# A change to a kernel

A Trainium2 kernel in raw Bass. Each change is traced through the code before it is run; then its result is given, and at the end why.

## The inputs

The reference program's inputs, by name, type and shape:

~~~text
x: float32 [4, 512, 128]
ctx_1024: float32 [4, 32, 128]
mask_Bx1xSxS2_ik1: int32 [4, 1, 512, 32]
g_xattn: float32 [4]
g_ffn: float32 [4]
L0_xattn_Wq: float32 [128, 128]
L0_xattn_bq: float32 [128]
L0_xattn_Wk: float32 [128, 128]
L0_xattn_bk: float32 [128]
L0_xattn_Wv: float32 [128, 128]
L0_xattn_bv: float32 [128]
L0_xattn_Wo: float32 [128, 128]
L0_xattn_bo: float32 [128]
L0_ffn_ln_scale: float32 [128]
L0_ffn_ln_bias: float32 [128]
L0_ffn_gate_w: float32 [8, 128]
L0_ffn_Wg: float32 [8, 128, 256]
L0_ffn_Wu: float32 [8, 128, 256]
L0_ffn_Wd: float32 [8, 256, 128]
L0_ffn_sWg: float32 [128, 256]
L0_ffn_sWu: float32 [128, 256]
L0_ffn_sWd: float32 [256, 128]
L1_xattn_ln1_g: float32 [128]
L1_xattn_ln1_b: float32 [128]
L1_xattn_ln2_g: float32 [128]
L1_xattn_ln2_b: float32 [128]
L1_xattn_Wq: float32 [128, 128]
L1_xattn_Wk: float32 [128, 128]
L1_xattn_Wv: float32 [128, 128]
L1_xattn_Wfc: float32 [128, 128]
L1_ffn_router_w: float32 [128, 8]
L1_ffn_w1: float32 [8, 128, 512]
L1_ffn_w2: float32 [8, 512, 128]
L1_ffn_bias: float32 [1, 1, 128]
L2_xattn_Wv: float32 [8, 8]
L2_xattn_Wk: float32 [8, 8]
L2_xattn_Wq: float32 [8, 8]
L2_xattn_Wout: float32 [128, 128]
L2_xattn_bout: float32 [128]
L2_ffn_router_w: float32 [8, 128]
L2_ffn_expert_bias: float32 [8]
L2_ffn_w1: float32 [8, 256, 128]
L2_ffn_w3: float32 [8, 256, 128]
L2_ffn_w2: float32 [8, 128, 256]
L2_ffn_sw1: float32 [2, 256, 128]
L2_ffn_sw3: float32 [2, 256, 128]
L2_ffn_sw2: float32 [2, 128, 256]
L3_xattn_Wq: float32 [128, 128]
L3_xattn_bq: float32 [128]
L3_xattn_Wv: float32 [128, 128]
L3_xattn_bv: float32 [128]
L3_ffn_Wr: float32 [128, 8]
L3_ffn_W1: float32 [8, 128, 512]
L3_ffn_b1: float32 [8, 512]
L3_ffn_W2: float32 [8, 512, 128]
L3_ffn_b2: float32 [8, 128]
~~~

## The kernel

This version passes the check below. Parts that the changes do not touch are left out, as marked.

~~~python
import concourse.bass as bass
from concourse import mybir
from contextlib import ExitStack
F32 = mybir.dt.float32
BF16 = mybir.dt.bfloat16
I32 = mybir.dt.int32
U32 = mybir.dt.uint32
ALU = mybir.AluOpType
ACT = mybir.ActivationFunctionType
AX = mybir.AxisListType
P = 128
B, S, D, KEYS = 4, 512, 128, 32
TOK = B * S
NTILE = TOK // P
NG = B
GT = S // P
HEADS, HD = 16, 8
HC = P // KEYS
NC = HEADS // HC
VW = HC * HD + HC
E = 8
EPS = 1e-5
LAYERS = 4
TOPK = [2, 2, 2, 1]
WIDE = 512
FC = [2, 4, 2, 4]
CAP = TOK // E
SEG = 2 * E
REGION = TOK + P
ROW = P + 1
NOWHERE = 2 * TOK
TILES = [(k * TOK + E * (P - 1)) // P for k in TOPK]
TILES[1] = SEG * CAP // P
MAXT = max(TILES)
RING = 4
TURN = 2 * RING
HEAD = RING + 2
def flamingo(nc, x_d, ctx_d, mask_d, cols_d, rows_d, attnw_d, small_d, w1_d, w2_d, b1_d, b2_d, out_d):
    ctx = ExitStack()
    with ctx:
        def sb(name, shape, dt=F32):
            return ctx.enter_context(nc.sbuf_tensor(name, shape, dt))
        def sem(name):
            return ctx.enter_context(nc.semaphore(name))
        x = sb("x", [P, NTILE, D])
        ctx_sb = sb("ctx_sb", [P, D])
        ctxn = sb("ctxn", [P, D])
        ctxT = sb("ctxT", [P, P])
        ctxTn = sb("ctxTn", [P, P])
        ctxR = sb("ctxR", [P, 2, B, HC, KEYS])
        cols = sb("cols", [P, 10 + 4 * E])
        rows = sb("rows", [P, 5 * P + 8 + 8])
        attnw = sb("attnw", [P, 11, P])
# ... lines 54 to 77 left out
        stat = sb("stat", [P, 2 * GT, 6])
        mv = sb("mv", [P, 2 * GT, 2])
        rstd = sb("rstd", [P, 2 * GT])
# ... lines 81 to 84 left out
        router0 = sb("router0", [P, E])
# ... lines 86 to 131 left out
        ident = sb("ident", [P, P])
        headmask = sb("headmask", [P, HEADS])
        chunkmask = sb("chunkmask", [P, HC])
        before = sb("before", [P, P], BF16)
# ... lines 136 to 148 left out
        bank = [ctx.enter_context(nc.psum_tensor(f"bank{i}", [P, 512], F32)) for i in range(8)]
        slots = nc.dram_tensor("slots", [E * REGION, ROW], F32, kind="Internal").ap()
        slots1 = nc.dram_tensor("slots1", [SEG * CAP, ROW], F32, kind="Internal").ap()
        result = nc.dram_tensor("result", [2 * TOK, D], F32, kind="Internal").ap()
        C = {n: cols[:, i:i + 1] for i, n in enumerate(
            ["bq0", "bk0", "ln1_g", "ln1_b", "ln2_g", "ln2_b", "ffn_g", "ffn_b", "bq3", "bv3"])}
        router = [cols[:, 10 + E * l:10 + E * (l + 1)] for l in range(LAYERS)]
        R = {n: i * P for i, n in enumerate(["bv0", "bo0", "bo2", "bv3", "ffn1"])}
        ebias = rows[:, 5 * P:5 * P + E]
        gates = rows[:, 5 * P + E:5 * P + E + 8]
        WQ = [attnw[:, 0, :], attnw[:, 4, :], blockw[:, 0, :], attnw[:, 9, :]]
        WK = [attnw[:, 1, :], attnw[:, 5, :], blockw[:, 1, :], attnw[:, 10, :]]
        WV = [attnw[:, 2, :], attnw[:, 6, :], blockw[:, 2, :], attnw[:, 10, :]]
        WO = [attnw[:, 3, :], attnw[:, 7, :], attnw[:, 8, :], None]
        SCALE = [HD ** -0.5, HD ** -0.5, D ** -0.5, 1.0]
        ld_ctx = sem("ld_ctx")
        ld_x = sem("ld_x")
        ld_more_x = sem("ld_more_x")
        ld_small = sem("ld_small")
# ... lines 168 to 186 left out
        Z = {n: sem(n) for n in names}
# ... lines 188 to 193 left out
        def grown(per_layer, l):
            return sum(per_layer[:l])
        PRE = [TILES[0], 0, TILES[2], 0]
        STAGED = [TILES[0], 0, TILES[2], TILES[3]]
        def tile_base(l, counts=TILES):
            return grown(counts, l)
        def ring_base(l, q, n=RING):
            return 16 * sum(len(range(q, TILES[i], n)) for i in range(l))
        def g_at(l, g):
            return l * NG + g
        def n_at(l, n):
            return l * NTILE + n
        PERIOD = [4, 4, 4, 3]
        AT = [dict(combine=-8, stats=-8, scale=-7, tokens=-6, context=-5, queries=-3.5, stats_r=7, scale_r=7,
                   tokens_r=10, logits=10, pick=11, ranks=12, scatter=12,
                   place=13, next_context=18),
              dict(combine=-9, stats=-7.5, scale=-7, tokens=-4, queries=-3, stats_r=7,
                   scale_r=8, tokens_r=10, logits=10, pick=11, ranks=11, scatter=11, place=12, next_context=18),
              dict(combine=-9, stats=-7, scale=-6, tokens=-5, queries=-4, stats_r=7, scale_r=8, tokens_r=9,
                   logits=10, pick=11, ranks=12, scatter=12, place=13, next_context=20),
              dict(combine=-11.5, stats=-11.5, scale=-6, tokens=-5, queries=-5, stats_r=4, scale_r=5, tokens_r=7,
                   logits=8, pick=9, ranks=9, place=10, scatter=11)]
        BANK_R = [(1, 1, 1), (1, 1, 1), (1, 1, 1), (1, 3, 5)]
        GROUPS = range(NG)
        NSH = [1, 0, 2, 0]
        FIRST_PART = [20, 0, 24, 0]
        AHEAD = [2, 0, 2, 0]
        LATE_AT = [[-10] * 5 + [-9], [], [-12] * 4 + [-11] * 3 + [-6, -5, -4], []]
        def parts_of(l, groups):
            parts = []
            for g in groups:
                parts += [(g, i) for i in range(2 * NSH[l])]
                if g > groups[0]:
                    parts.insert(len(parts) - 2 * NSH[l] + 1, (g - 1, 2 * NSH[l]))
            return parts + [(groups[-1], 2 * NSH[l])] if len(groups) else parts
        def shared_parts(l):
            return parts_of(l, range(AHEAD[l])) if NSH[l] else []
        def late_parts(l):
            return parts_of(l, range(AHEAD[l], NG)) if NSH[l] else []
        def shared_slot(l, g):
            return 2 * (g % 2) if NSH[l] == 1 else 0
        def last_step(l):
            return int(max(AT[l]["place"], AT[l]["scatter"] + 3) + 0.5) + PERIOD[l] * (NG - 1)
        def walk(l, tile, pieces, part=None):
            for s in range(int(min(AT[l].values())) - 1, last_step(l) + 1):
                for now in (s - 0.5, s):
                    if now == s:
                        tile(l, s)
                    for distance, groups, piece in pieces:
                        g, rest = divmod(now - distance, PERIOD[l])
                        if rest == 0 and g in groups:
                            piece(l, int(g))
                if part is not None and l and NSH[l - 1]:
                    for at, (g, i) in zip(LATE_AT[l - 1], late_parts(l - 1)):
                        if at == s:
                            part(l - 1, g, i)
                if part is not None and FIRST_PART[l] <= s < FIRST_PART[l] + len(shared_parts(l)):
                    part(l, *shared_parts(l)[s - FIRST_PART[l]])
        def rest_of_parts(l, part, between=None):
            rest = shared_parts(l)[max(0, last_step(l) + 1 - FIRST_PART[l]):]
            for g, i in rest[:1]:
                part(l, g, i)
            if between is not None:
                between(l)
            for g, i in rest[1:]:
                part(l, g, i)
        def numbers(engine, table, start, n, top):
            return nc.values_load_multi_w_load_instructions(
                table[0:1, bass.ds(start, n) if not isinstance(start, int) else slice(start, start + n)],
                engines=[engine], min_val=0, max_val=top,
                skip_runtime_bounds_check_because="the table's entries are clamped when it is made")[1]
        def steps(tiles, step, engine=None):
            e = {}
            for s in range(tiles + 2):
                if s < tiles and engine is not None:
                    e[s] = s // RING if engine[1] == 1 else numbers(engine[0], tab_e, s, 1, E - 1)[0]
                step(s, e)
                e.pop(s - 2, None)
        block = ctx.enter_context(nc.Block())
        @block.sync
        def _(sp):
            x_rows = x_d.rearrange("(t p) d -> p t d", p=P)
            sp.dma_start(ctx_sb[:], ctx_d).then_inc(ld_ctx, 16)
            sp.dma_start(x[:, 0:GT], x_rows[:, 0:GT]).then_inc(ld_x, 16)
            sp.dma_start(cols[:], cols_d).then_inc(ld_small, 16)
            sp.dma_start(attnw[:, 0:4], attnw_d[:, 0:4]).then_inc(ld_small, 16)
            sp.dma_start(rows[:], rows_d.to_broadcast([P, 5 * P + 16])).then_inc(ld_small, 16)
            sp.dma_start(x[:, GT:], x_rows[:, GT:]).then_inc(ld_more_x, 16)
            sp.dma_start(mask_i, mask_d).then_inc(ld_mask, 16)
            sp.dma_start(attnw[:, 4:], attnw_d[:, 4:]).then_inc(ld_attn, 16)
            sp.dma_start(w1[0][:], w1_d[0]).then_inc(ld_w[0], 16)
            sp.dma_start(w2[0][:, 0:(E + 1) * 2], w2_d[0]).then_inc(ld_w[0], 16)
            sp.wait_ge(const, 1)
            sp.dma_start(slots1.rearrange("(t p) d -> p t d", p=P),
                         zeros[:].unsqueeze(1).to_broadcast([P, SEG * CAP // P, ROW])).then_inc(zero_done, 16)
            for h in range(HEADS):
                sp.dma_start(small[h * HD:(h + 1) * HD], small_d).then_inc(ld_heads, 16)
# ... lines 291 to 293 left out
            for l in range(LAYERS):
# ... lines 295 to 306 left out
                def load(s, r):
                    q = s % RING
                    if s >= RING:
                        sp.wait_ge(Z["t_x"], s + (base - RING + 1))
                        sp.wait_ge(Z["t_id"], s + (base - RING + 1))
                    sp.dma_start(xg[:, q, :], src[bass.ds(r, P), :]).then_inc(filled[q], 16)
                def starts(first, n):
                    if l == 1:
                        return [(first + i) * P for i in range(n)]
                    return numbers(mybir.EngineType.SP, tab_r, first, n, E * REGION - P)
# ... lines 317 to 331 left out
                if l == 1:
                    sp.dma_start(b1[:], b1_d).then_inc(ld_w[3], 16)
                    sp.dma_start(b2, b2_d.to_broadcast([P, E * D])).then_inc(ld_w[3], 16)
            for g in range(NG):
                sp.wait_ge(Z["x_done"], g + 1)
# ... lines 337 to 340 left out
        def _(pool):
# ... lines 342 to 383 left out
            def own(instruction):
                selfs[0] += 1
                instruction.then_inc(Z["p_self"], 1)
                pool.wait_ge(Z["p_self"], selfs[0])
            def roots(lo, hi, done, twice=False):
                pool.tensor_scalar(shift[:, lo:hi], mv[:, lo:hi, 0], -1.0, None, ALU.mult)
                if twice:
                    own(pool.tensor_scalar(rstd[:, lo:hi], mv[:, lo:hi, 1], 1 + EPS, EPS * EPS, ALU.mult, ALU.add))
                else:
                    own(pool.tensor_scalar(rstd[:, lo:hi], mv[:, lo:hi, 1], EPS, None, ALU.add))
                own(pool.tensor_tensor(rstd[:, lo:hi], rstd[:, lo:hi], minus_half[:, lo:hi], ALU.pow))
                pool.tensor_tensor(shift[:, lo:hi], shift[:, lo:hi], rstd[:, lo:hi],
                                   ALU.mult).then_inc(done, 1)
            def root(l, g):
                pool.wait_ge(Z["a_stat"], g_at(l, g) + 1)
                if g_at(l, g):
                    pool.wait_ge(Z["a_sc"], g_at(l, g))
                roots(0, GT, Z["a_root"], twice=l == 1)
# ... lines 402 to 414 left out
            def scatter_rows(k, half):
                def scatter(l, g):
                    if k >= TOPK[l]:
                        return
                    pool.wait_ge(Z["r_pos"], g_at(l, g) + 1)
                    if k == 1:
                        pool.wait_ge(Z["r_rows"], g_at(l, g) + 1)
                    if l == 1 and g == 0 and k == half == 0:
                        pool.wait_ge(zero_done, 16)
                    for t in range(g * GT + half * GT // 2, g * GT + (half + 1) * GT // 2):
                        pool.indirect_dma_start(
                            out=(slots1 if l == 1 else slots)[:, :],
                            out_offset=bass.IndirectOffsetOnAxis(ap=pos[:, t, k:k + 1], axis=0),
                            in_=pay[:, k, t, :], in_offset=None,
                            bounds_check=(SEG * CAP if l == 1 else E * REGION) - 1, oob_is_err=False).then_inc(scat[l], 16)
                return scatter
            def context(l, g):
                pool.wait_ge(Z["c_stat"], 1)
                roots(GT, GT + 1, Z["c_root"])
            for l in range(LAYERS):
                at = AT[l]
                walk(l, lambda l, s: None, [
                    (at["stats"], GROUPS, root),
                    (at["context"] if l == 0 else 0, (0,) if l == 0 else (), context),
                    (at["stats_r"], GROUPS, root_routed),
                    *[(at["scatter"] + 2 * k + half, GROUPS, scatter_rows(k, half))
                      for k in range(TOPK[l]) for half in range(2)]])
                base = tile_base(l)
                for s in range(TILES[l]):
                    pool.wait_ge(Z["t_ysb"], s + (base + 1))
# ... lines 445 to 451 left out
        def _(pe):
            pe.wait_ge(const, 2)
            def context(l, g=0):
                src = ctxTn if l == 1 else ctxT
                out = bank[5]
                if l == 0:
                    pe.wait_ge(ld_ctx, 16)
                    pe.transpose(out[:, 0:P], ctx_sb[:], ident[:])
                    pe.wait_ge(Z["c_norm"], 1)
                    pe.transpose(out[:, P:2 * P], ctxn[:], ident[:]).then_inc(Z["c_t"], 1)
                    pe.wait_ge(Z["c_T"], 1)
                    pe.wait_ge(ld_small, 16 * 3)
                    pe.matmul(out[:, 3 * P:3 * P + E], C["ffn_b"].to_broadcast([P, P]), router[0], start=True, stop=True)
                if l == 1:
                    pe.wait_ge(ld_attn, 16)
                if l == 2:
                    pe.wait_ge(blk_done, 1)
                pe.matmul(out[:, 0:P], WK[l], src[:], start=True, stop=True).then_inc(Z["c_k"], 1)
                if l < 3:
                    for b in range(B):
                        keys = ctxR[:, 1 if l == 1 else 0, b].rearrange("p j k -> p (j k)")
                        last = pe.matmul(bank[6][:, b * P:(b + 1) * P], keys, WV[l], start=True, stop=l != 0)
                        if l == 0:
                            last = pe.matmul(bank[6][:, b * P:(b + 1) * P], ones[:],
                                             rows[0:1, R["bv0"]:R["bv0"] + P], start=False, stop=True)
                else:
                    for b in range(B):
                        pe.matmul(bank[6][0:KEYS, b * P:(b + 1) * P], src[:, b * KEYS:(b + 1) * KEYS], WV[l],
                                  start=True, stop=False)
                        last = pe.matmul(bank[6][0:KEYS, b * P:(b + 1) * P], ones[:, 0:KEYS],
                                         rows[0:1, R["bv3"]:R["bv3"] + P], start=False, stop=True)
                last.then_inc(Z["c_v"], 1)
            def next_context(l, g):
                context(l + 1)
            def transpose_tokens(l, g):
                pe.wait_ge(Z["a_sc"], g_at(l, g) + 1)
                for t in range(GT):
                    last = pe.transpose(bank[0][:, t * P:(t + 1) * P], xn[:, t, :], ident[:])
                last.then_inc(Z["a_xt"], 1)
            def queries(l, g):
                pe.wait_ge(Z["a_xT"], g_at(l, g) + 1)
                if l == g == 0:
                    pe.wait_ge(ld_small, 16 * 3)
                pe.matmul(bank[0][:], WQ[l], xT[:], start=True, stop=True).then_inc(Z["a_q"], 1)
            def tile(l, s):
# ... lines 497 to 542 left out
                if 0 <= s - 2 < NTILE:
                    n, N = s - 2, n_at(l, s - 2)
                    pe.wait_ge(Z["a_o"], N + 1)
                    if N >= 1:
                        pe.wait_ge(Z["a_oT"], N)
                    pe.transpose(bank[5][:, 0:P], o[:, n % 2, :], ident[:]).then_inc(Z["a_ot"], 1)
            def scores3(l, g):
                pe.wait_ge(Z["a_qT"], g_at(l, g) + 1)
                pe.wait_ge(Z["a_sub"], n_at(3, g))
                if g == 0:
                    pe.wait_ge(Z["s_x"], 2 * NG)
                for t in range(GT):
                    last = pe.matmul(bank[2][:, t * KEYS:(t + 1) * KEYS], qT[:, g % 2, t * P:(t + 1) * P],
                                     kT[:, g * KEYS:(g + 1) * KEYS], start=True, stop=True)
                last.then_inc(Z["a_s"], 1)
            def transpose3(l, g):
                pe.wait_ge(Z["a_o"], n_at(3, g) + 1)
                pe.wait_ge(Z["a_pT"], n_at(3, g))
                for t in range(GT):
                    last = pe.transpose(bank[4][0:KEYS, t * P:(t + 1) * P], prob[:, 0, t, :], ident[:])
                last.then_inc(Z["a_pt"], 1)
            def values3(l, g):
                pe.wait_ge(Z["a_pT"], n_at(3, g) + 1)
                pe.wait_ge(Z["a_x"], n_at(3, g))
                for t in range(GT):
                    last = pe.matmul(bank[6][:, t * P:(t + 1) * P], probT[0:KEYS, 0, t, :], v3[:, g, :],
                                     start=True, stop=True)
                last.then_inc(Z["a_pr"], 1)
            def transpose_routed(l, g):
                pe.wait_ge(Z["r_sc"], g_at(l, g) + 1)
                if g_at(l, g) and (l < 3 or g == 0):
                    pe.wait_ge(Z["r_pos"], g_at(l, g))
                elif l == 3:
                    pe.wait_ge(Z["r_xT"], g_at(l, g))
                for t in range(GT):
                    last = pe.transpose(bank[1][:, t * P:(t + 1) * P], pay[:, 0, g * GT + t, 0:D], ident[:])
                last.then_inc(Z["r_xt"], 1)
            def logits(l, g):
                pe.wait_ge(Z["r_xT"], g_at(l, g) + 1)
                if l == 3 and g:
                    pe.wait_ge(Z["r_pick"], g_at(l, g))
                src = xfT[:, g * S:(g + 1) * S]
                w = router[l] if l else router0[:]
                for t in range(GT):
                    last = pe.matmul(bank[BANK_R[l][1]][:, t * E:(t + 1) * E], src[:, t * P:(t + 1) * P], w,
                                     start=True, stop=True)
                last.then_inc(Z["r_lg"], 1)
# ... lines 590 to 594 left out
                def add(out, w, counts, n, start=False, stop=False):
                    if l == 1:
                        return pe.matmul(out, w[:], counts.to_broadcast([P, n, 2, E]), start=start, stop=stop)
                    for k in range(TOPK[l]):
                        last = pe.matmul(out, w[:], counts[:, :, k:k + 1, :].to_broadcast([P, n, 2, E]),
                                         start=start and k == 0, stop=stop and k == TOPK[l] - 1)
                    return last
# ... lines 602 to 614 left out
            def spread_tables(l):
                if l == 1:
                    return
                n = TILES[l]
                pe.wait_ge(Z["m_diag"], max(1, l))
                pe.matmul(bank[BANK_R[l][2]][:, 0:3 * n].rearrange("p (i n) -> p i n", i=3), onesb[:],
                          diagonals[:, :, 0:n], start=True, stop=True).then_inc(Z["m_row"], 1)
# ... lines 622 to 648 left out
            def experts(l):
# ... lines 650 to 654 left out
                def transpose_x(k):
                    q = k % RING
                    pe.wait_ge(filled[q], 16 * (k // RING + 1) + ring_base(l, q))
                    pe.transpose(bank[k % 2][:, 0:P], xg[:, q, 0:D], ident[:]).then_inc(Z["t_x"], 1)
                def first(k, e):
                    p = k % 2
                    pe.wait_ge(Z["t_xT"], k + (base + 1))
                    if l != 1:
                        pe.wait_ge(Z["t_w"], k + (sbase + 1))
                    weights = w1f[:, e * WIDE:(e + 1) * WIDE] if l == 1 else wide[:, p]
                    for c in range(WIDE // P):
                        last = pe.matmul(bank[2 + p][:, c * P:(c + 1) * P], weights[:, c * P:(c + 1) * P], xgT[:, p, :],
                                         start=True, stop=True)
                    last.then_inc(Z["t_h"], 1)
                def second(k, e):
                    pe.wait_ge(Z["t_hid"], k + (base + 1))
                    if l == 1 and k == 0:
                        pe.wait_ge(Z["c_blk"], l + 2)
                    if k >= 2:
                        pe.wait_ge(Z["t_ysb"], k + (base - 1))
                    for c in range(nf):
                        last = pe.matmul(bank[6 + k % 2][:, 0:D], hid[:, k % 2, c * P:(c + 1) * P],
                                         w2f[:, bass.ds(e * (nf * D) + c * D, D)], start=c == 0, stop=c == nf - 1)
                    last.then_inc(Z["t_y"], 1)
                n = TILES[l]
                def step(k, e):
                    if k < n:
                        transpose_x(k)
                    if 0 <= k - 1 < n:
                        first(k - 1, e[k - 1])
                    if 0 <= k - 2 < n:
                        second(k - 2, e[k - 2])
                steps(n, step, (mybir.EngineType.PE, l))
            for l in range(LAYERS):
                three = GROUPS if l == 3 else ()
                at = AT[l]
                walk(l, tile, [
                    (at["context"] if l == 0 else 0, (0,) if l == 0 else (), context),
                    (at["next_context"] if l < 3 else 0, (0,) if l < 3 else (), next_context),
                    (at["tokens"], GROUPS, transpose_tokens),
                    (at["queries"], GROUPS, queries),
                    (0, three, scores3), (2, three, transpose3), (3, three, values3),
                    (at["tokens_r"], GROUPS, transpose_routed),
                    (at["logits"], GROUPS, logits),
# ... lines 699 to 704 left out
        def _(act):
            act.wait_ge(const, 1)
            def preload(function):
                act.activation(unused[:], zeros[:, 0:1], function)
                act.drain()
            def context(l, g=0):
                src = bank[5]
                if l == 0:
                    act.wait_ge(ld_small, 16 * 3)
                    act.activation(tg[:], gates, ACT.Tanh).then_inc(tg_done, 1)
                    preload(ACT.Exp)
                    act.wait_ge(Z["c_t"], 1)
                    act.copy(ctxT[:], src[:, 0:P])
                    act.activation(ctxTn[:], src[:, P:2 * P], ACT.Identity, bias=C["ln1_b"],
                                       scale=C["ln1_g"])
                    act.drain()
                    for i, keys in enumerate((ctxT, ctxTn)):
                        for b in range(B):
                            last = act.copy(ctxR[:, i, b], keys[:, b * KEYS:(b + 1) * KEYS].unsqueeze(1)
                                            .to_broadcast([P, HC, KEYS]))
                    last.then_inc(Z["c_T"], 1)
                act.wait_ge(Z["c_k"], l + 1)
                if l in (0, 3):
                    act.activation(kT[:], src[:, 0:P], ACT.Identity,
                                   bias=C["bk0" if l == 0 else "bv3"]).then_inc(Z["c_kT"], 1)
                else:
                    act.copy(kT[:], src[:, 0:P]).then_inc(Z["c_kT"], 1)
            def next_context(l, g):
                context(l + 1)
            def scale(dst, src, lo, done):
                for t in range(GT):
                    last = act.activation(dst(t), src(t), ACT.Identity, bias=shift[:, lo + t:lo + t + 1],
                                          scale=rstd[:, lo + t:lo + t + 1])
                last.then_inc(done, 1)
            def scale_tokens(l, g):
                act.wait_ge(Z["a_root"], g_at(l, g) + 1)
                if g_at(l, g):
                    act.wait_ge(Z["a_xt"], g_at(l, g))
                scale(lambda t: xn[:, t, :], lambda t: x[:, g * GT + t, :], 0, Z["a_sc"])
            def scale_routed(l, g):
                act.wait_ge(Z["r_root"], g_at(l, g) + 1)
                scale(lambda t: pay[:, 0, g * GT + t, 0:D], lambda t: x[:, g * GT + t, :], GT, Z["r_sc"])
            def copy_tokens(l, g):
                act.wait_ge(Z["a_xt"], g_at(l, g) + 1)
                if g_at(l, g):
                    act.wait_ge(Z["a_q"], g_at(l, g))
                if l == 1:
                    act.activation(xT[:], bank[0][:], ACT.Identity, bias=C["ln2_b"], scale=C["ln2_g"]).then_inc(Z["a_xT"], 1)
                else:
                    act.copy(xT[:], bank[0][:]).then_inc(Z["a_xT"], 1)
            def copy_queries(l, g):
                act.wait_ge(Z["a_q"], g_at(l, g) + 1)
                if l in (0, 3):
                    act.activation(qT[:, g % 2], bank[0][:], ACT.Identity,
                                   bias=C["bq0" if l == 0 else "bq3"]).then_inc(Z["a_qT"], 1)
                else:
                    act.copy(qT[:, g % 2], bank[0][:]).then_inc(Z["a_qT"], 1)
            def tile(l, s):
                if l == 3:
                    return
                if 0 <= s - 1 < NTILE:
                    n, N = s - 1, n_at(l, s - 1)
                    act.wait_ge(Z["a_pt"], N + 1)
                    if N >= 2:
                        act.wait_ge(Z["a_pv"], N - 1)
                    act.copy(probT[:, n % 2].rearrange("p c n -> p (c n)"), bank[4][:]).then_inc(Z["a_pT"], 1)
                if 0 <= s < NTILE:
                    act.wait_ge(Z["a_sub"], n_at(l, s) + 1)
                    act.activation(prob[:, s % 2], prob[:, s % 2], ACT.Exp, scale=SCALE[l]).then_inc(Z["a_exp"], 1)
                if 0 <= s - 2 < NTILE:
                    n, N = s - 2, n_at(l, s - 2)
                    act.wait_ge(Z["a_ot"], N + 1)
                    if N >= 2:
                        act.wait_ge(Z["a_pr"], N - 1)
                    act.copy(oT[:, n % 2, :], bank[5][:, 0:P]).then_inc(Z["a_oT"], 1)
            def exp3(l, g):
                act.wait_ge(Z["a_sub"], n_at(3, g) + 1)
                act.activation(prob[:, 0, 0:GT, :], prob[:, 0, 0:GT, :], ACT.Exp).then_inc(Z["a_exp"], 1)
            def copy3(l, g):
                act.wait_ge(Z["a_pt"], n_at(3, g) + 1)
                act.wait_ge(Z["a_pr"], n_at(3, g))
                act.copy(probT[0:KEYS, 0].rearrange("p t n -> p (t n)"), bank[4][0:KEYS, :]).then_inc(Z["a_pT"], 1)
            def copy_routed(l, g):
                act.wait_ge(Z["r_xt"], g_at(l, g) + 1)
                act.copy(xfT[:, g * S:(g + 1) * S], bank[1][:]).then_inc(Z["r_xT"], 1)
                if TOPK[l] == 2:
                    act.wait_ge(Z["r_sc"], g_at(l, g) + 1)
                    act.copy(pay[:, 1, g * GT:(g + 1) * GT, 0:D],
                             pay[:, 0, g * GT:(g + 1) * GT, 0:D]).then_inc(Z["r_rows"], 1)
            def exp_logits(l):
                act.wait_ge(Z["r_top"], l + 1)
                act.activation(ex[:], ex[:], ACT.Exp).then_inc(Z["r_ex"], 1)
            def shared(l, g, i):
                if i < 2 * NSH[l]:
                    n, c = 2 * (NG * grown(NSH, l) + NSH[l] * g) + i, i % 2
                    act.wait_ge(Z["s_h"], n + 1)
                    if n >= 2:
                        act.wait_ge(Z["s_act"], n - 1)
                    act.activation(gat[:, c, :], bank[2 + c][:], ACT.Silu).then_inc(Z["s_gate"], 1)
                elif (g, i) == late_parts(l)[-1]:
                    preload(ACT.Exp)
            def experts(l):
                base = tile_base(l)
                nf = FC[l]
                def copy_x(k):
                    act.wait_ge(Z["t_x"], k + (base + 1))
                    act.copy(xgT[:, k % 2, :], bank[k % 2][:, 0:P]).then_inc(Z["t_xT"], 1)
                def function(k, e):
                    p = k % 2
# ... lines 814 to 822 left out
                    for c in range(nf):
                        last = act.activation(hid[:, p, c * P:(c + 1) * P], bank[2 + p][:, c * P:(c + 1) * P], ACT.Gelu,
                                              bias=b1[:, bass.ds(e * nf + c, 1)])
                    last.then_inc(Z["t_hid"], 1)
                n = TILES[l]
                def step(k, e):
                    if k < n:
                        copy_x(k)
                    if 0 <= k - 1 < n:
                        function(k - 1, e.get(k - 1))
                steps(n, step, (mybir.EngineType.Activation, l) if l == 3 else None)
            for l in range(LAYERS):
                three = GROUPS if l == 3 else ()
                at = AT[l]
                walk(l, tile, [
                    (at["context"] if l == 0 else 0, (0,) if l == 0 else (), context),
                    (at["next_context"] if l < 3 else 0, (0,) if l < 3 else (), next_context),
                    (at["scale"], GROUPS, scale_tokens),
                    (at["tokens"], GROUPS, copy_tokens),
                    (at["queries"], GROUPS, copy_queries),
                    (0, three, exp3), (2, three, copy3),
                    (at["scale_r"], GROUPS, scale_routed),
                    (at["tokens_r"], GROUPS, copy_routed)], shared)
                exp_logits(l)
                if l in (1, 3):
                    preload(ACT.Gelu_apprx_tanh if l == 1 else ACT.Gelu)
                rest_of_parts(l, shared)
                if l == 3:
# ... lines 851 to 856 left out
        def _(dve):
            dve.wait_ge(const, 2)
            def statistics(g, lo, done):
                dve.drain()
                for t in range(GT):
                    dve.bn_stats(stat[:, lo + t, :], x[:, g * GT + t, :])
                dve.drain()
                for t in range(GT):
                    last = dve.bn_aggr(mv[:, lo + t, :], stat[:, lo + t, :])
                last.then_inc(done, 1)
            def stats(l, g):
                if g_at(l, g):
                    dve.wait_ge(Z["a_root"], g_at(l, g))
                if l == 0 and g < 2:
                    dve.wait_ge((ld_x, ld_more_x)[g], 16)
                statistics(g, 0, Z["a_stat"])
            def stats_routed(l, g):
                if g_at(l, g):
                    dve.wait_ge(Z["r_root"], g_at(l, g))
                if l == 0 and g:
                    dve.wait_ge(Z["r_again"], g)
                elif l == 1 and g == 0:
                    dve.wait_ge(Z["r_again"], NG)
                statistics(g, GT, Z["r_stat"])
            def prepare(l, g):
                dve.wait_ge(ld_mask, 16)
                dve.tensor_scalar(maskT[:], mask_i, 0.0, -1e20, ALU.is_equal, ALU.mult)
                dve.wait_ge(tg_done, 1)
                dve.tensor_scalar(brow[:], rows[:, R["ffn1"]:R["ffn1"] + P], tg[:, 5:6], None, ALU.mult)
            def bias_rows(i, name):
                dve.drain()
                dve.tensor_scalar(bo_left[:, 0], rows[:, R[name]:R[name] + P], 1.0 / KEYS, None, ALU.mult)
                dve.drain()
                for c in range(HC - 1):
                    dve.tensor_copy(bo_parts[:, c], bo_left[:, c])
                    dve.drain()
                    if c + 1 < HC - 1:
                        dve.tensor_tensor(bo_left[:, c + 1], bo_left[:, c], bo_parts[:, c], ALU.subtract)
                    if c == 0:
                        last = dve.tensor_scalar(bo_rows[:, i], bo_parts[:, 0], chunkmask[:, 0:1], None, ALU.mult)
                    else:
                        last = dve.scalar_tensor_tensor(bo_rows[:, i], bo_parts[:, c], chunkmask[:, c:c + 1], bo_rows[:, i],
                                                        ALU.mult, ALU.add)
                    if c + 1 < HC - 1:
                        dve.drain()
                last.then_inc(Z["bo_rows"], 1)
            def context(l, g=0):
                if l == 0:
                    dve.wait_ge(ld_ctx, 16)
                    dve.bn_stats(stat[:, GT, :], ctx_sb[:])
                    dve.drain()
                    dve.bn_aggr(mv[:, GT, :], stat[:, GT, :]).then_inc(Z["c_stat"], 1)
                    dve.wait_ge(Z["c_root"], 1)
                    dve.tensor_scalar(ctxn[:], ctx_sb[:], mv[:, GT, 0:1], rstd[:, GT:GT + 1], ALU.subtract,
                                      ALU.mult).then_inc(Z["c_norm"], 1)
                    dve.tensor_copy(vblk[:, :, :, HC * HD:VW].rearrange("p b c j -> p (b c) j"),
                                    chunkmask[:].unsqueeze(1).to_broadcast([P, B * NC, HC]))
                    dve.wait_ge(ld_small, 16 * 3)
                    dve.tensor_scalar(router0[:], router[0], C["ffn_g"], None, ALU.mult)
                    bias_rows(0, "bo0")
                    bias_rows(1, "bo2")
                if l == 2:
                    dve.wait_ge(ld_heads, 16 * HEADS)
                    for i in range(3):
                        last = dve.tensor_tensor(blockw[:, i, :].rearrange("p (h e) -> p h e", h=HEADS),
                                                 small[:, i, :].unsqueeze(1).to_broadcast([P, HEADS, HD]),
                                                 headmask[:].unsqueeze(2).to_broadcast([P, HEADS, HD]), ALU.mult)
                    last.then_inc(blk_done, 1)
                if l < 3:
                    dve.wait_ge(Z["c_kT"], l + 1)
                    if l == 0:
                        dve.tensor_copy(router0_b[:], bank[5][:, 3 * P:3 * P + E])
                    for b in range(B):
                        dve.tensor_tensor(kblk[:, b],
                                          kT[:, b * KEYS:(b + 1) * KEYS].unsqueeze(1).to_broadcast([P, HEADS, KEYS]),
                                          headmask[:].unsqueeze(2).to_broadcast([P, HEADS, KEYS]), ALU.mult)
                    dve.wait_ge(Z["c_v"], l + 1)
                    for b in range(B):
                        last = dve.tensor_tensor(
                            vblk[:, b, :, 0:HC * HD].rearrange("p c (j d) -> p c j d", j=HC),
                            bank[6][:, b * P:(b + 1) * P].rearrange("p (c j d) -> p c j d", c=NC, j=HC),
                            chunkmask[:].unsqueeze(1).unsqueeze(3).to_broadcast([P, NC, HC, HD]), ALU.mult)
                    last.then_inc(Z["c_blk"], 1)
                else:
                    dve.wait_ge(Z["c_kT"], l + 1)
                    dve.wait_ge(Z["c_v"], l + 1)
                    dve.tensor_copy(v3[:].rearrange("p b d -> p (b d)"), bank[6][0:KEYS, :]).then_inc(Z["c_blk"], 1)
            def next_context(l, g):
                context(l + 1)
            def tile(l, s):
# ... lines 947 to 958 left out
                if soft:
                    N = n_at(l, s)
# ... lines 961 to 965 left out
                if norm:
                    if M >= 2:
                        dve.wait_ge(Z["a_ot"], M - 1)
                    dve.tensor_tensor(o[:, p, :].rearrange("p (c j d) -> p c j d", c=NC, j=HC),
                                      pv[:, :, 0:HC * HD].rearrange("p c (j d) -> p c j d", j=HC),
                                      rinv[:, p, :].rearrange("p (c j) -> p c j", c=NC).unsqueeze(3)
                                      .to_broadcast([P, NC, HC, HD]), ALU.mult).then_inc(Z["a_o"], 1)
                if soft:
                    if N >= 2:
                        dve.wait_ge(Z["a_pt"], N - 1)
                    dve.tensor_tensor(prob[:, s % 2], sc, mx[:, s % 2, :].unsqueeze(2).to_broadcast([P, HEADS, KEYS]),
                                      ALU.subtract).then_inc(Z["a_sub"], 1)
            def soft3(l, g):
                dve.wait_ge(Z["a_s"], n_at(3, g) + 1)
                dve.wait_ge(Z["a_pt"], n_at(3, g))
                sc = bank[2][:, 0:GT * KEYS].rearrange("p (t k) -> p t k", t=GT)
                dve.tensor_reduce(mx[:, 0, 0:GT], sc, AX.X, ALU.max)
                dve.drain()
                dve.tensor_tensor(prob[:, 0, 0:GT, :], sc, mx[:, 0, 0:GT].unsqueeze(2).to_broadcast([P, GT, KEYS]),
                                  ALU.subtract).then_inc(Z["a_sub"], 1)
            def norm3(l, g):
                dve.wait_ge(Z["a_exp"], n_at(3, g) + 1)
                dve.tensor_reduce(rinv[:, 0, 0:GT], prob[:, 0, 0:GT, :], AX.X, ALU.add)
                dve.drain()
                dve.reciprocal(rinv[:, 1, 0:GT], rinv[:, 0, 0:GT])
                dve.drain()
                dve.tensor_tensor(prob[:, 0, 0:GT, :], prob[:, 0, 0:GT, :],
                                  rinv[:, 1, 0:GT].unsqueeze(2).to_broadcast([P, GT, KEYS]),
                                  ALU.mult).then_inc(Z["a_o"], 1)
            def into_x3(l, g):
                dve.wait_ge(Z["a_pr"], n_at(3, g) + 1)
                xs = x[:, g * GT:(g + 1) * GT].rearrange("p t d -> p (t d)")
                dve.scalar_tensor_tensor(xs, bank[6][:], tg[:, 3:4], xs, ALU.mult, ALU.add).then_inc(Z["a_x"], 1)
# ... lines 999 to 1060 left out
            def tables(l):
                dve.tensor_tensor(ex[:], top[:], top[:, :, 0:1].to_broadcast([P, NTILE, 8]),
                                  ALU.subtract).then_inc(Z["r_top"], 1)
                if l == 1:
                    dve.tensor_copy(count[:], bank[1][:, GT * SEG:(GT + 1) * SEG])
# ... lines 1066 to 1138 left out
            def experts(l):
# ... lines 1140 to 1143 left out
                def ids(k):
                    q, i = k % RING, k % TURN
                    dve.wait_ge(filled[q], 16 * (k // RING + 1) + ring_base(l, q))
                    dve.scalar_tensor_tensor(row[:, i:i + 1], xg[:, q, D:D + 1], valid[:, k:k + 1],
                                             away[:, k:k + 1], ALU.mult, ALU.add).then_inc(Z["t_id"], 1)
                def stage(k, e):
                    if k >= 2 and l == 3:
                        dve.wait_ge(Z["t_h"], k + (base - 1))
                    dve.tensor_scalar(wide[:, k % 2, :], w1f[:, bass.ds(e * WIDE, WIDE)], 1.0, None,
                                      ALU.mult).then_inc(Z["t_w"], 1)
                def gate_up(k):
                    p = k % 2
                    dve.wait_ge(Z["t_pre"], k + (pbase + 1))
                    dve.tensor_tensor(hid[:, p, 0:256], pre[:, p, 0:256], bank[2 + p][:, 256:512], ALU.mult).then_inc(Z["t_hid"], 1)
                def copy_y(k, e):
                    p, q = k % 2, k % RING
                    dve.wait_ge(Z["t_y"], k + (base + 1))
                    if k >= RING:
                        dve.wait_ge(put[q], 16 * (k // RING) + ring_base(l, q))
                    if l == 3:
                        dve.tensor_tensor(ysb[:, q, :], bank[6 + p][:, 0:D], b2[:, bass.ds(e * D, D)], ALU.add).then_inc(Z["t_ysb"], 1)
                    else:
                        dve.tensor_copy(ysb[:, q, :], bank[6 + p][:, 0:D]).then_inc(Z["t_ysb"], 1)
                def step(k, e):
                    if k < n:
                        if l != 1:
                            stage(k, e[k])
                        ids(k)
                    if l in (0, 2) and 0 <= k - 1 < n:
                        gate_up(k - 1)
                    if 0 <= k - 2 < n:
                        copy_y(k - 2, e.get(k - 2))
                steps(n, step, (mybir.EngineType.DVE, l) if l != 1 else None)
                weights(l)
            def combine(l, g):
                dve.wait_ge(back[g], 16 * sum(TOPK[:l + 1]))
                dve.drain()
# ... lines 1181 to 1191 left out
            def combine_last(l, g):
                combine(l - 1, g)
            for l in range(LAYERS):
                three = GROUPS if l == 3 else ()
                at = AT[l]
                walk(l, tile, [
                    (0, three, soft3), (1, three, norm3), (4, three, into_x3),
                    (at["combine"], GROUPS if l else (), combine_last),
                    (at["stats"], GROUPS, stats),
                    (at["context"] if l == 0 else 0, (0,) if l == 0 else (), context),
                    (at["next_context"] if l < 3 else 0, (0,) if l < 3 else (), next_context),
                    (1, (0,) if l == 0 else (), prepare),
                    (at["stats_r"], GROUPS, stats_routed),
                    (at["pick"], GROUPS, pick),
                    (at["place"], GROUPS, place_rows)], shared)
                if l == 3:
                    dve.wait_ge(ld_w[3], 16 * 4)
                tables(l)
                rest_of_parts(l, shared)
                experts(l)
            for g in range(NG):
                combine(LAYERS - 1, g)
def kernel(**inputs):
    import numpy as np
# ... lines 1216 to 1219 left out
    def columns(*names):
        return [a[n].reshape(P, 1) for n in names]
    def wide(*parts):
        return c(np.concatenate(parts, axis=2).transpose(1, 0, 2))
    def tall(w):
        e, f, d = w.shape
        return c(w.reshape(e, f // P, P, d).transpose(2, 0, 1, 3).reshape(P, e * (f // P), d))
    def stack(*ws):
        return np.concatenate([w if w.ndim == 3 else w[None] for w in ws], axis=0)
# ... lines 1229 to 1233 left out
    attnw = c(np.stack([a["L0_xattn_Wq"].T, a["L0_xattn_Wk"].T, a["L0_xattn_Wv"].T, a["L0_xattn_Wo"].T,
                        a["L1_xattn_Wq"], a["L1_xattn_Wk"], a["L1_xattn_Wv"], a["L1_xattn_Wfc"],
                        a["L2_xattn_Wout"].T, a["L3_xattn_Wq"], a["L3_xattn_Wv"]], axis=1))
    small = c(np.stack([a["L2_xattn_Wq"].T, a["L2_xattn_Wk"].T, a["L2_xattn_Wv"].T], axis=1))
    T = lambda w: w.transpose(0, 2, 1)
# ... lines 1239 to 1249 left out
    h = {n: nc.dram_tensor(f"in_{n}", v.shape, mybir.dt.from_np(v.dtype), kind="ExternalInput").ap()
         for n, v in arrays.items()}
    out = nc.dram_tensor("out_0", (TOK, D), F32, kind="ExternalOutput").ap()
# ... lines 1253 to 1257 left out
~~~

## The check

Each version is built for the chip and then run in the instruction-level simulator with its race detector on. The run must end, and the outputs must be finite and agree with the reference within bounds. A version can fail by a data race, a semaphore race, a deadlock, NaN or inf, wrong values, a read of memory that it has not written, or a refusal by the build. The simulator fills memory that was never written with NaN and refuses most reads of bytes that still belong to an earlier tile.

## Change 1, to the kernel above

~~~diff
--- before.py
+++ after.py
@@ -204,7 +204,8 @@
         def n_at(l, n):
             return l * NTILE + n
         PERIOD = [4, 4, 4, 3]
-        AT = [dict(combine=-8, stats=-8, scale=-7, tokens=-6, context=-5, queries=-3.5, stats_r=7, scale_r=7,
+        AT = [dict(combine=-8, stats=-8, scale=-5, tokens=-3, context_T=-8, context=-7, queries=-2,
+                   context_stat=1, context_root=2, context_norm=3, context_nT=5, stats_r=7, scale_r=7,
                    tokens_r=10, logits=10, pick=11, ranks=12, scatter=12,
                    place=13, next_context=18),
               dict(combine=-9, stats=-7.5, scale=-7, tokens=-4, queries=-3, stats_r=7,
@@ -273,10 +274,10 @@
         @block.sync
         def _(sp):
             x_rows = x_d.rearrange("(t p) d -> p t d", p=P)
+            sp.dma_start(x[:, 0:GT], x_rows[:, 0:GT]).then_inc(ld_x, 16)
             sp.dma_start(ctx_sb[:], ctx_d).then_inc(ld_ctx, 16)
-            sp.dma_start(x[:, 0:GT], x_rows[:, 0:GT]).then_inc(ld_x, 16)
+            sp.dma_start(attnw[:, 0:4], attnw_d[:, 0:4]).then_inc(ld_small, 16)
             sp.dma_start(cols[:], cols_d).then_inc(ld_small, 16)
-            sp.dma_start(attnw[:, 0:4], attnw_d[:, 0:4]).then_inc(ld_small, 16)
             sp.dma_start(rows[:], rows_d.to_broadcast([P, 5 * P + 16])).then_inc(ld_small, 16)
             sp.dma_start(x[:, GT:], x_rows[:, GT:]).then_inc(ld_more_x, 16)
             sp.dma_start(mask_i, mask_d).then_inc(ld_mask, 16)
@@ -435,7 +436,7 @@
                 at = AT[l]
                 walk(l, lambda l, s: None, [
                     (at["stats"], GROUPS, root),
-                    (at["context"] if l == 0 else 0, (0,) if l == 0 else (), context),
+                    *([(at["context_root"], (0,), context)] if l == 0 else []),
                     (at["stats_r"], GROUPS, root_routed),
                     *[(at["scatter"] + 2 * k + half, GROUPS, scatter_rows(k, half))
                       for k in range(TOPK[l]) for half in range(2)]])
@@ -455,10 +456,6 @@
                 src = ctxTn if l == 1 else ctxT
                 out = bank[5]
                 if l == 0:
-                    pe.wait_ge(ld_ctx, 16)
-                    pe.transpose(out[:, 0:P], ctx_sb[:], ident[:])
-                    pe.wait_ge(Z["c_norm"], 1)
-                    pe.transpose(out[:, P:2 * P], ctxn[:], ident[:]).then_inc(Z["c_t"], 1)
                     pe.wait_ge(Z["c_T"], 1)
                     pe.wait_ge(ld_small, 16 * 3)
                     pe.matmul(out[:, 3 * P:3 * P + E], C["ffn_b"].to_broadcast([P, P]), router[0], start=True, stop=True)
@@ -481,7 +478,14 @@
                         last = pe.matmul(bank[6][0:KEYS, b * P:(b + 1) * P], ones[:, 0:KEYS],
                                          rows[0:1, R["bv3"]:R["bv3"] + P], start=False, stop=True)
                 last.then_inc(Z["c_v"], 1)
+            def context_T(l, g):
+                pe.wait_ge(ld_ctx, 16)
+                pe.transpose(bank[5][:, 0:P], ctx_sb[:], ident[:]).then_inc(Z["c_t"], 1)
+            def context_nT(l, g):
+                pe.wait_ge(Z["c_norm"], 1)
+                pe.transpose(bank[1][:, 0:P], ctxn[:], ident[:]).then_inc(Z["c_t"], 1)
             def next_context(l, g):
+                pe.wait_ge(Z["c_T"], 2)
                 context(l + 1)
             def transpose_tokens(l, g):
                 pe.wait_ge(Z["a_sc"], g_at(l, g) + 1)
@@ -570,6 +574,8 @@
                 last.then_inc(Z["a_pr"], 1)
             def transpose_routed(l, g):
                 pe.wait_ge(Z["r_sc"], g_at(l, g) + 1)
+                if l == g == 0:
+                    pe.wait_ge(Z["c_T"], 2)
                 if g_at(l, g) and (l < 3 or g == 0):
                     pe.wait_ge(Z["r_pos"], g_at(l, g))
                 elif l == 3:
@@ -689,7 +695,8 @@
                 three = GROUPS if l == 3 else ()
                 at = AT[l]
                 walk(l, tile, [
-                    (at["context"] if l == 0 else 0, (0,) if l == 0 else (), context),
+                    *([(at["context_T"], (0,), context_T), (at["context"], (0,), context),
+                       (at["context_nT"], (0,), context_nT)] if l == 0 else []),
                     (at["next_context"] if l < 3 else 0, (0,) if l < 3 else (), next_context),
                     (at["tokens"], GROUPS, transpose_tokens),
                     (at["queries"], GROUPS, queries),
@@ -712,23 +719,27 @@
                 if l == 0:
                     act.wait_ge(ld_small, 16 * 3)
                     act.activation(tg[:], gates, ACT.Tanh).then_inc(tg_done, 1)
-                    preload(ACT.Exp)
-                    act.wait_ge(Z["c_t"], 1)
-                    act.copy(ctxT[:], src[:, 0:P])
-                    act.activation(ctxTn[:], src[:, P:2 * P], ACT.Identity, bias=C["ln1_b"],
-                                       scale=C["ln1_g"])
-                    act.drain()
-                    for i, keys in enumerate((ctxT, ctxTn)):
-                        for b in range(B):
-                            last = act.copy(ctxR[:, i, b], keys[:, b * KEYS:(b + 1) * KEYS].unsqueeze(1)
-                                            .to_broadcast([P, HC, KEYS]))
-                    last.then_inc(Z["c_T"], 1)
                 act.wait_ge(Z["c_k"], l + 1)
                 if l in (0, 3):
                     act.activation(kT[:], src[:, 0:P], ACT.Identity,
                                    bias=C["bk0" if l == 0 else "bv3"]).then_inc(Z["c_kT"], 1)
                 else:
                     act.copy(kT[:], src[:, 0:P]).then_inc(Z["c_kT"], 1)
+            def repeat_keys(i, keys):
+                act.drain()
+                for b in range(B):
+                    last = act.copy(ctxR[:, i, b], keys[:, b * KEYS:(b + 1) * KEYS].unsqueeze(1)
+                                    .to_broadcast([P, HC, KEYS]))
+                last.then_inc(Z["c_T"], 1)
+            def context_T(l, g):
+                preload(ACT.Exp)
+                act.wait_ge(Z["c_t"], 1)
+                act.copy(ctxT[:], bank[5][:, 0:P])
+                repeat_keys(0, ctxT)
+            def context_nT(l, g):
+                act.wait_ge(Z["c_t"], 2)
+                act.activation(ctxTn[:], bank[1][:, 0:P], ACT.Identity, bias=C["ln1_b"], scale=C["ln1_g"])
+                repeat_keys(1, ctxTn)
             def next_context(l, g):
                 context(l + 1)
             def scale(dst, src, lo, done):
@@ -835,7 +846,8 @@
                 three = GROUPS if l == 3 else ()
                 at = AT[l]
                 walk(l, tile, [
-                    (at["context"] if l == 0 else 0, (0,) if l == 0 else (), context),
+                    *([(at["context_T"], (0,), context_T), (at["context"], (0,), context),
+                       (at["context_nT"], (0,), context_nT)] if l == 0 else []),
                     (at["next_context"] if l < 3 else 0, (0,) if l < 3 else (), next_context),
                     (at["scale"], GROUPS, scale_tokens),
                     (at["tokens"], GROUPS, copy_tokens),
@@ -900,21 +912,24 @@
                     if c + 1 < HC - 1:
                         dve.drain()
                 last.then_inc(Z["bo_rows"], 1)
+            def context_stat(l, g):
+                dve.wait_ge(ld_ctx, 16)
+                dve.bn_stats(stat[:, GT, :], ctx_sb[:])
+                dve.drain()
+                dve.bn_aggr(mv[:, GT, :], stat[:, GT, :]).then_inc(Z["c_stat"], 1)
+                dve.wait_ge(ld_small, 16 * 3)
+                dve.tensor_scalar(router0[:], router[0], C["ffn_g"], None, ALU.mult)
+                bias_rows(0, "bo0")
+            def context_norm(l, g):
+                dve.wait_ge(Z["c_root"], 1)
+                dve.tensor_scalar(ctxn[:], ctx_sb[:], mv[:, GT, 0:1], rstd[:, GT:GT + 1], ALU.subtract,
+                                  ALU.mult).then_inc(Z["c_norm"], 1)
+            def more_bias(l, g):
+                bias_rows(1, "bo2")
             def context(l, g=0):
                 if l == 0:
-                    dve.wait_ge(ld_ctx, 16)
-                    dve.bn_stats(stat[:, GT, :], ctx_sb[:])
-                    dve.drain()
-                    dve.bn_aggr(mv[:, GT, :], stat[:, GT, :]).then_inc(Z["c_stat"], 1)
-                    dve.wait_ge(Z["c_root"], 1)
-                    dve.tensor_scalar(ctxn[:], ctx_sb[:], mv[:, GT, 0:1], rstd[:, GT:GT + 1], ALU.subtract,
-                                      ALU.mult).then_inc(Z["c_norm"], 1)
                     dve.tensor_copy(vblk[:, :, :, HC * HD:VW].rearrange("p b c j -> p (b c) j"),
                                     chunkmask[:].unsqueeze(1).to_broadcast([P, B * NC, HC]))
-                    dve.wait_ge(ld_small, 16 * 3)
-                    dve.tensor_scalar(router0[:], router[0], C["ffn_g"], None, ALU.mult)
-                    bias_rows(0, "bo0")
-                    bias_rows(1, "bo2")
                 if l == 2:
                     dve.wait_ge(ld_heads, 16 * HEADS)
                     for i in range(3):
@@ -1198,9 +1213,9 @@
                     (0, three, soft3), (1, three, norm3), (4, three, into_x3),
                     (at["combine"], GROUPS if l else (), combine_last),
                     (at["stats"], GROUPS, stats),
-                    (at["context"] if l == 0 else 0, (0,) if l == 0 else (), context),
+                    *([(at["context"], (0,), context), (at["context_stat"], (0,), context_stat),
+                       (at["context_norm"], (0,), context_norm), (4, (0,), prepare), (6, (0,), more_bias)] if l == 0 else []),
                     (at["next_context"] if l < 3 else 0, (0,) if l < 3 else (), next_context),
-                    (1, (0,) if l == 0 else (), prepare),
                     (at["stats_r"], GROUPS, stats_routed),
                     (at["pick"], GROUPS, pick),
                     (at["place"], GROUPS, place_rows)], shared)
~~~

### Trace

1. Hunks in order.
   - `AT[0]`: scale -5, tokens -3, context -7, queries -2; new keys context_T -8, context_stat 1, context_root 2, context_norm 3, context_nT 5.
   - SP: the `x` load goes first, and `attnw[:, 0:4]` goes before `cols`; sems ld_x, ld_ctx, ld_small.
   - Pool: `context` moves to step 2; mv, rstd and shift column GT.
   - PE: two transposes leave `context`. `context_T` writes bank 5, `context_nT` writes bank 1, each incrementing c_t. `next_context` and the first `transpose_routed` wait for c_T 2.
   - ACT: `context` keeps the tanh and kT; `context_T` and `context_nT` fill ctxT, ctxTn and ctxR halves 0 and 1, with one c_T increment each.
   - DVE: `context` is split into `context_stat`, `context_norm` and `more_bias`; `prepare` goes from step 1 to step 4.

2. Schedule lookups. `walk` starts at `int(min(AT[l].values())) - 1`, which is -9, so step -8 is visited. `divmod(now - distance, PERIOD[l])` gives g=0 at s=1, 2, 3 and 5 for the four new late pieces, and later multiples fail `g in (0,)`. The new keys exist only in layer 0; each lookup sits inside `[...] if l == 0 else []`, so other layers never evaluate it.

3. SP reorder. Can a wait on ld_small be met with one load missing? Every printed wait is `16 * 3`, which needs all three loads in full, so their order is irrelevant. ld_x and ld_ctx each have one load.

4. First steps by hand. At -8 DVE runs stats g0 (ld_x), Pool runs root g0, PE transposes ctx_sb into bank 5 (ld_ctx, c_t=1), and ACT waits c_t 1, copies ctxT, drains, and fills `ctxR[:, 0]` (c_T=1). At -7 PE waits c_T 1, so ACT has finished reading bank 5; it writes columns 384..391 and then 0..127 (c_k=1), followed by bank 6 (c_v=1). ACT waits ld_small 48, does the tanh, waits c_k 1 and writes kT (c_kT=1). DVE waits c_kT and c_v and ends with c_blk=1. Layer 0 reads `ctxR[:, 0, b]`, which c_T 1 covers. No engine waits there on a later step.

5. Do the later query steps break buffer reuse? Bank 0: PE tokens g1 at step 1 waits a_sc 2, from ACT scale g1 at -1, which lies behind copy_queries g0 at -2 on ACT's strict FIFO queue. For g2 the steps are scale 3, behind queries g1 at 2; for g3, scale 7 behind queries g2 at 6. xn is held by the a_xt wait, xT by the a_q wait. `qT[:, 0]` is rewritten at step 6 for g2; by then ACT has waited `a_sub` for tile 3 at step 3, so PE's scores from group 0 are done. Tile 4 needs qT g1, produced at step 2; tile 12 needs g3, produced at step 10.

6. Waiting chain for roots: Pool g1 at -4 needs a_sc 1 (ACT -5), g2 at 0 needs a_sc 2 (ACT -1), g3 at 4 needs a_sc 3 (ACT 3). DVE stats g3 at step 4 needs a_root 3, from Pool step 0. All of these point backwards in steps.

7. Column GT of stat, mv, rstd and shift. DVE step 1 does bn_stats, drain, bn_aggr with c_stat. Pool step 2 waits it; DVE step 3 waits `c_root` and reads mv and rstd. The next writer is `stats_routed` at step 7, on DVE after that wait and after a drain; Pool's `root_routed` follows r_stat (its body is partly omitted). Attention statistics use columns 0..3 only. No overlap remains.

8. `context_nT`. PE step 5 waits c_norm (DVE step 3), writes ctxn transposed into bank 1, and c_t reaches 2. ACT waits `c_t` 2 after its tile 5, which needs only PE work placed before that piece. cols, for ln1_g and ln1_b, is covered by ACT's own ld_small wait at -7. Drain, then `ctxR[:, 1]`, then c_T=2. Both increments of c_t come from PE and both of c_T from ACT, in program order, so a count cannot be met by another engine's increment.

9. Is bank 1 occupied at step 5 of layer 0? PE's tile is partly omitted. However, `transpose_routed` fills all of bank 1 from step 10 while tiles 10..15 still run, with no printed wait on tile semaphores, so tiles appear not to use it. Routing's first write is step 10, now behind `pe.wait_ge(Z["c_T"], 2)`, after ACT's read of the bank. The Trainium skill's PSUM page says two engines in one bank and quadrant at once is an error; that wait excludes it here.

10. Removed DVE waits. `context` at -7 no longer waits ld_small or ld_ctx. Its remaining reads are chunkmask, headmask, kT, bank 5 and bank 6: constants, c_kT and c_v. `context_stat` waits both loads before using ctx_sb, router and rows. `prepare` and `more_bias` come later on the same engine.

11. `prepare` at 4: does a tile at steps 2..4 lose its tg ordering? The tanh precedes the kT activation on ACT's FIFO, and DVE waited c_kT at -7, so tg is ordered anyway. maskT and brow: at the old position tiles 0 and 1 already ran before them, so the softmax of those tiles did not need the mask. `pick`, a possible reader, is at step 11 and omitted.

12. router0 is written at DVE step 1; PE logits at step 10 follow r_stat (after a drain), r_root, r_sc and r_xT. router0_b still copies bank 5 after c_kT, and PE's next write there, the o transpose at step 2, waits a_o from later DVE work.

13. bo_rows: count 1 now arrives at DVE step 1, count 2 at step 6. PE's waiting line is left out. Layer 0 would need row set 0 at the output projection, around step 3 (o is transposed at `s - 2`), and DVE step 1 needs only PE steps up to 1, so a wait for 1 there is met. A wait for 2 there in layer 0 would close a cycle; nothing printed shows that.

14. `next_context` at 18: PE waits c_T 2 before reading ctxTn and `ctxR[:, 1]`, replacing the single old c_T. Later layers find it already satisfied. ACT's preload of Exp now precedes the tanh; that changes only which table is active, and `unused` has the same writer as before.

15. Weighing: no printed line yields a cycle, an unordered access or an unwritten read. The riskiest new access is the bank 1 transpose at step 5, closed by the `c_T` 2 wait in `transpose_routed`. The residual doubt is the unseen bo_rows wait, which would be a deadlock. The forecast is a pass.

Verdict before the run: it passes the check (chance of passing: 80 in 100).

### Result

The version passed the check.

## Why change 1 passed

A near version failed with a data race:

~~~text
PsumBankConflict: PSUM bank conflict (core 0): Activation READ(bank5) and the earlier PE WRITE(bank5) both use PSUM bank 5, partitions 0-31, and nothing orders them: the earlier instruction is PE instruction #79 and engine Activation is only synchronized with PE instructions through #78.
Prior Instruction I-3009 :  PE Matmult wait:S[c_norm]>=1 out=[dt.float32@bank5_set+128:[[512, 128], [1, 128]]] in=[dt.float32@ident_set:[[128, 128], [1, 128]], dt.float32@ctxn_set:[[128, 128], [1, 128]]] start_tensor_calc=True stop_tensor_calc=True is_transpose=True tile_size=(128, 128) tile_position=(0, 0)  update:S[c_t]++1
[cut]
~~~

From that version to this one:

~~~diff
--- before.py
+++ after.py
@@ -484,5 +484,5 @@
             def context_nT(l, g):
                 pe.wait_ge(Z["c_norm"], 1)
-                pe.transpose(bank[5][:, P:2 * P], ctxn[:], ident[:]).then_inc(Z["c_t"], 1)
+                pe.transpose(bank[1][:, 0:P], ctxn[:], ident[:]).then_inc(Z["c_t"], 1)
             def next_context(l, g):
                 pe.wait_ge(Z["c_T"], 2)
@@ -575,4 +575,6 @@
             def transpose_routed(l, g):
                 pe.wait_ge(Z["r_sc"], g_at(l, g) + 1)
+                if l == g == 0:
+                    pe.wait_ge(Z["c_T"], 2)
                 if g_at(l, g) and (l < 3 or g == 0):
                     pe.wait_ge(Z["r_pos"], g_at(l, g))
@@ -737,5 +739,5 @@
             def context_nT(l, g):
                 act.wait_ge(Z["c_t"], 2)
-                act.activation(ctxTn[:], bank[5][:, P:2 * P], ACT.Identity, bias=C["ln1_b"], scale=C["ln1_g"])
+                act.activation(ctxTn[:], bank[1][:, 0:P], ACT.Identity, bias=C["ln1_b"], scale=C["ln1_g"])
                 repeat_keys(1, ctxTn)
             def next_context(l, g):
~~~

The riskiest place is `context_nT`, at step 5 of layer 0, when the attention tiles already use bank 5. In PE's stream the step-5 tile ends with `pe.transpose(bank[5][:, 0:P], o[:, n % 2, :], ident[:])` for n=3, and `context_nT` follows.

The near version wrote `bank[5][:, P:2 * P]` there after waiting only for `c_norm`. The message names that write, PE #79 at `bank5_set+128`, against an Activation read of bank 5 synchronized only through #78. The read's instruction is cut off; it is likely `act.copy(oT[:, n % 2, :], bank[5][:, 0:P])`, released by `a_ot`, with #78 the o transpose. The columns are disjoint, but the Trainium skill's PSUM page counts a collision by bank and 32-partition quadrant, and the message applies the bank rule too.

The original kernel did both transposes at step -5, before any tile, and ACT waited for `c_t` after the second.

This version writes `bank[1][:, 0:P]`. ACT reads it after `c_t` 2. The next printed bank 1 write, `transpose_routed` at step 10, waits for `pe.wait_ge(Z["c_T"], 2)`, which follows that read. A version with bank 1 but without this wait is not shown.

On a chip. No chip run of this version is shown, and a pass in the simulator leaves that open.

The trace in hindsight. Steps 8 and 9 decided it: the transposed context sits in bank 1, ACT reads it after `c_t` 2, and routing waits for `c_T` 2. The trace did not say that bank 5 would have collided with the tiles' o copies.

The recounts hold: scale at -5, -1, 3, 7; tokens at -3, 1, 5, 9; queries at -2, 2, 6, 10.

Steps 5, 8, 9 and 11 lean on left-out parts of tile or `pick`, step 7 on `root_routed`, whose body is left out entirely rather than partly, and step 13 on an unseen `bo_rows` wait. The pass settles these for the simulator: no cycle through `bo_rows`, and no conflict in bank 1.

To carry over. When a PE write moves from before a loop into it, list what other engines read from that PSUM bank at that step, disjoint columns included. If another bank is chosen, check that its next writer waits for the read.
